# A change to a kernel

A Trainium2 kernel in raw Bass. Each change is traced through the code before it is run; then its result is given, and at the end why.

## The inputs

From the reference program:

~~~python
kernel_name = 'mk_hybrid_d1_jaxref_r8_b96e72'
~~~

The reference program's inputs, by name, type and shape:

~~~text
L0_attn_a_input_data: float32 [16, 256, 128]
L0_attn_a_qk: float32 [128, 128]
L0_attn_a_ov: float32 [128, 128]
L0_attn_b_ln1_g: float32 [128]
L0_attn_b_ln1_b: float32 [128]
L0_attn_b_w_in: float32 [128, 512]
L0_attn_b_w_conv: float32 [256, 4]
L0_attn_b_b_conv: float32 [256]
L0_attn_b_w_xproj: float32 [256, 96]
L0_attn_b_w_dt: float32 [64, 256]
L0_attn_b_b_dt: float32 [256]
L0_attn_b_A_log: float32 [256, 16]
L0_attn_b_Dp: float32 [256]
L0_attn_b_w_out: float32 [256, 128]
L0_attn_b_ln2_g: float32 [128]
L0_attn_b_ln2_b: float32 [128]
L0_attn_b_w_ff1: float32 [128, 512]
L0_attn_b_b_ff1: float32 [512]
L0_attn_b_w_ff2: float32 [512, 128]
L0_attn_b_b_ff2: float32 [128]
L0_ffn_Wg: float32 [128, 8]
L0_ffn_W1: float32 [8, 128, 256]
L0_ffn_W2: float32 [8, 256, 128]
~~~

## The kernel

This version passes the check below. Parts that the changes do not touch are left out, as marked.

~~~python
from contextlib import ExitStack
import concourse.bass as bass
from concourse import mybir
P = 128
ALU = mybir.AluOpType
ACT = mybir.ActivationFunctionType
AX = mybir.AxisListType.X
F32 = mybir.dt.float32
BF16 = mybir.dt.bfloat16
I32 = mybir.dt.int32
EPS = 1e-5
MASKED = -1e30
DIGITS = 15
class Chain:
    def __init__(self, eng, sem):
        self.eng, self.sem = eng, sem
        self.base, self.i, self.per, self.trips, self.k = 0, None, 0, 0, 0
    def loop(self, i, per, trips):
        self.base += self.k
        self.i, self.per, self.trips, self.k = i, per, trips, 0
    def end(self):
        assert self.k == self.per, (self.k, self.per)
        self.base += self.per * self.trips
        self.i, self.k = None, 0
    def step(self, ins):
        ins.then_inc(self.sem, 1)
        self.k += 1
    def wait(self):
        at = self.base + self.k
        self.eng.wait_ge(self.sem, at if self.i is None else self.i * self.per + at)
    def link(self, ins):
        self.step(ins)
        self.wait()
def hybrid_kernel(nc, x_in, qk, ov, ln1_g, ln1_b, w_in, w_conv, b_conv, w_xproj, w_dt, b_dt, A_log, Dp, w_out,
                  ln2_g, ln2_b, w_ff1, b_ff1, w_ff2, b_ff2, Wg, W1, W2, out, routed_in, routed_out):
    B, S, D = x_in.shape
    T = B * S
    NT = T // P
    E = Wg.shape[1]
    F = W1.shape[2]
    FC = F // P
    CAP = max(1, T // E)
    RT = (T + E * (P - 1)) // P
    DI, TAPS = w_conv.shape
    NB = DI // P
    N = A_log.shape[1]
    R = w_dt.shape[0]
    FF = w_ff1.shape[1]
    FFC = FF // P
    G = 512
    NG = T // G
    GT = G // P
    GB = G // S
    PAD = TAPS - 1
    SP_ = S + PAD
    BC3 = 3 * 2 * N
    assert NT * E == 256 and RT % 3 == 0 and BC3 == 96 and S == 2 * P
    with ExitStack() as ctx:
        def sb(name, shape, dt=F32):
            return ctx.enter_context(nc.sbuf_tensor(name, shape, dt))
        def sem(name):
            return ctx.enter_context(nc.semaphore(name))
        bank = [ctx.enter_context(nc.psum_tensor(f"bank{k}", [P, 512], F32)) for k in range(4)]
        decay_ps = ctx.enter_context(nc.psum_tensor("decay_ps", [P, 2, NB, G], F32))
        bank += [decay_ps[:, s, b, :] for s in range(2) for b in range(NB)]
        bank = [b[:, :] for b in bank]
        X = sb("X", [P, NT, D])
        r_delta = sb("r_delta", [P, NB, T])
        r_du = sb("r_du", [P, NB, T])
        r_xm = sb("r_xm", [P, NB, T])
        r_zs = sb("r_zs", [P, NB, T])
# ... lines 72 to 74 left out
        taps = r_du[:, 0, 0:TAPS * G].rearrange("p (k t) -> p k t", k=TAPS)
        conv_sum = r_du[:, 0, TAPS * G:(TAPS + 1) * G]
        XN = r_zs[:, 0, :].rearrange("p (j d) -> p j d", j=NT)
        Y = r_zs[:, 1, :].rearrange("p (j d) -> p j d", j=NT)
        XA = r_delta[:, 0, :].rearrange("p (j d) -> p j d", j=NT)
        early = r_delta[:, 1, :]
        mask, qk_s, ov_s = early[:, 0:S], early[:, S:S + D], early[:, S + D:S + 2 * D]
        wconv_row = early[0:1, 512:512 + TAPS * DI].rearrange("p (k c) -> p k c", k=TAPS)
        kcmp = early[:, 1536:1536 + RT * E].rearrange("p (k e) -> p k e", e=E)
        ktab = early[:, 1856:1856 + RT]
        e8 = early[:, 1984:2048].rearrange("p (k e) -> p k e", e=E)
        work = sb("work", [P, max(6144, 2048 + B * SP_)])
        def carve(at, *shape):
            n = 1
            for k in shape:
                n *= k
            names = " ".join("abcd"[:len(shape)])
            v = work[:, at:at + n]
            if len(shape) > 1:
                v = v.rearrange(f"p ({names}) -> p {names}", **dict(zip("abcd", shape)))
            return v
# ... lines 96 to 111 left out
        probT = carve(4096, 2, P)
        thr_row = carve(4352, P)
        reached = carve(4480, 3, 2, P)
        xin = carve(4096, 3, P)
        rxT = carve(4480, 3, P)
        W1x = carve(0, 3, F)
        rhT = carve(768, 3, F)
        ry = carve(1536, 3, P)
# ... lines 120 to 131 left out
        ident = sb("ident", [P, P])
# ... lines 133 to 136 left out
        resets = sb("resets", [P, E, NT])
        em8 = sb("em8", [P, E, NT])
        kk = sb("kk", [P, RT, E])
        etab = sb("etab", [P, RT // 3], I32)
        same_expert = sb("same_expert", [P, P], BF16)
        digits = sb("digits", [P, 3], I32)
        least_bits = sb("least_bits", [P, 1], I32)
# ... lines 144 to 149 left out
        pos = sb("pos", [P, NT], I32)
# ... lines 151 to 184 left out
        s_first_const = sem("s_first_const")
        s_const = sem("s_const")
        s_passed = sem("s_passed")
        s_zeros = sem("s_zeros")
        s_x = [sem(f"s_x{q}") for q in range(4)]
        s_attn_w = sem("s_attn_w")
        s_weights = sem("s_weights")
        s_experts = [sem(f"s_experts{n}") for n in range(2)]
        s_routed_clear = sem("s_routed_clear")
        v_chain, a_chain, g_chain = sem("v_chain"), sem("a_chain"), sem("g_chain")
        a_xn = sem("a_xn")
        a_xT_ps = sem("a_xT_ps")
# ... lines 197 to 209 left out
            def __init__(self, tag):
                self.xs = sem(f"{tag}_xs")
                self.ps = sem(f"{tag}_ps")
                self.xT = sem(f"{tag}_xT")
        class Ffn:
            def __init__(self, l):
# ... lines 216 to 223 left out
                self.flags = sem(f"f{l}_flags")
                self.counts = sem(f"f{l}_counts")
                self.routed = sem(f"f{l}_routed")
                self.scattered = sem(f"f{l}_scattered")
                self.loaded = sem(f"f{l}_loaded")
                self.x_ps = sem(f"f{l}_x_ps")
                self.x = sem(f"f{l}_x")
                self.h_ps = sem(f"f{l}_h_ps")
# ... lines 232 to 237 left out
        ffn = [Ffn(0), Ffn(1)]
# ... lines 239 to 277 left out
        out_tiles = out.rearrange("b (h p) d -> p (b h) d", p=P)
        def col(v, axis=1):
            return v.unsqueeze(axis)
        def over_tiles(v):
            return col(v, 2).broadcast_to([P, E, NT])
        def over_experts(v):
            return col(v, 1).broadcast_to([P, E, NT])
        def by_tile(v):
            return v.rearrange("p e j -> p j e")
        def tokens_of(g, n):
            return bass.ds(g * G + n // N * G, G)
        def rows(routed, i):
            return routed[bass.ds(i * (3 * P), 3 * P), :].rearrange("(k p) d -> p k d", p=P)
        def apart(eng, semaphore, value):
            eng.wait_ge(semaphore, value)
            eng.sem_inc(s_passed, 1)
        block = ctx.enter_context(nc.Block())
        N_WEIGHTS = 20
        FIRST = 1
        ATT_LOOP = (B - 4) // 2
        @block.sync
        def _(sp):
            for q in range(4):
                a, b = q * NT // 4, (q + 1) * NT // 4
                sp.dma_start(X[:, a:b, :], x_tiles[:, a:b, :]).then_inc(s_x[q], 16)
            sp.dma_start(qk_s[:, :], qk).then_inc(s_attn_w, 16)
            sp.dma_start(ov_s[:, :], ov).then_inc(s_attn_w, 16)
            def experts(n):
                sp.dma_start(W1s, W1.rearrange("e d f -> d e f")).then_inc(s_experts[n], 16)
                for c in range(FC):
                    sp.dma_start(W2s[:, :, c, :], W2[:, c * P:(c + 1) * P, :].rearrange("e p d -> p e d")).then_inc(
                        s_experts[n], 16)
            experts(0)
            def ld(dst, src):
                sp.dma_start(dst, src).then_inc(s_weights, 16)
            with nc.allow_non_contiguous_dma(reason="small weights"):
                ld(Wg_s[:, :], Wg)
                for v, w in ((g1, ln1_g), (b1, ln1_b), (g2, ln2_g), (b2, ln2_b)):
                    ld(v[:, :], w.rearrange("(p a) -> p a", a=1))
                ld(win_s[:, :], w_in)
                ld(wconv_row[0:1, :, :], w_conv.rearrange("(a c) k -> a k c", a=1))
                ld(wconv_s[:, :], w_conv[P:2 * P, :])
                ld(bconv_s[:, :], b_conv.rearrange("(b p) -> p b", p=P))
                ld(wx_s[:, :, :], w_xproj.rearrange("(b p) r -> p b r", p=P))
                ld(wdt_s[:, :], w_dt)
                ld(bdt_s[:, :], b_dt.rearrange("(b p) -> p b", p=P))
                ld(Aneg[:, :, :], A_log.rearrange("(b p) n -> p b n", p=P))
                ld(Dp_s[:, :], Dp.rearrange("(b p) -> p b", p=P))
                ld(wout_s[:, :, :], w_out.rearrange("(b p) d -> p b d", p=P))
                ld(wff1_s[:, :], w_ff1)
                ld(bff1_s[:, :], b_ff1.rearrange("(c p) -> p c", p=P))
                ld(wff2_s[:, :, :], w_ff2.rearrange("(c p) d -> p c d", p=P))
                ld(bff2_s[:, :], b_ff2.rearrange("(a d) -> a d", a=1).broadcast_to([P, D]))
            sp.wait_ge(s_zeros, 1)
            sp.dma_start(routed_in.rearrange("(k p) d -> p k d", p=P),
                         col(Y[:, 0, :]).broadcast_to([P, RT, D])).then_inc(s_routed_clear, 16)
            def routed_tiles(f):
                def store(i):
                    sp.wait_ge(f.y, i + 2)
                    sp.dma_start(rows(routed_out, i), ry).then_inc(f.stored, 16)
                sp.sem_inc(f.stored, 16)
                with sp.Fori(0, RT // 3) as i:
                    store(i)
            routed_tiles(ffn[0])
            sp.wait_ge(c_gated, NG + 1)
            experts(1)
            routed_tiles(ffn[1])
            for g in range(NG):
                a, b = g * GT, (g + 1) * GT
                sp.wait_ge(ffn[1].added, g + 1)
                sp.dma_start(out_tiles[:, a:b, :], X[:, a:b, :]).then_inc(s_out, 16)
            sp.wait_ge(s_out, 16 * NG)
        @block.gpsimd
        def _(pool):
            ch = Chain(pool, g_chain)
            pool.memset(Y[:, 0, :], 0.0).then_inc(s_zeros, 1)
            ch.step(pool.memset(ident[:, :], 0.0))
            ch.link(pool.memset(mask[:, :], 0.0))
            ch.step(pool.affine_select(out=ident[:, :], in_=ident[:, :], compare_op=ALU.not_equal, fill=1.0, base=0,
# ... lines 357 to 364 left out
            ch.step(pool.memset(ones_row[:, :], 1.0))
            ch.step(pool.memset(one_c[:, :], 1.0))
            ch.step(pool.iota(em8[:, :, :], [[1, E], [0, NT]], base=-E, channel_multiplier=0,
                              allow_small_or_imprecise_dtypes=True))
            ch.step(pool.memset(same_expert[:, :], 1.0))
            ch.step(pool.iota(digits[:, :], [[1, 3]], base=1, channel_multiplier=0))
            ch.link(pool.iota(kk[:, :, :], [[1, RT], [0, E]], base=0, channel_multiplier=0,
# ... lines 372 to 387 left out
            def convolve(g):
                pool.wait_ge(m_taps, g + 3)
                ch.link(pool.tensor_tensor(taps[:, 3], taps[:, 3], taps[:, 0], ALU.add))
                ch.link(pool.tensor_tensor(taps[:, 3], taps[:, 3], taps[:, 1], ALU.add))
                pool.tensor_tensor(conv_sum, taps[:, 3], taps[:, 2], ALU.add).then_inc(m_conv, 1)
            def routed(f, between=None):
                pool.wait_ge(f.routed, 1)
                pool.wait_ge(s_routed_clear, 16)
                pool.wait_ge(f.copied, NG + f.ahead)
                for j in range(NT):
                    pool.indirect_dma_start(out=routed_in, out_offset=bass.IndirectOffsetOnAxis(
                        ap=pos[:, j:j + 1], axis=0), in_=XN[:, j, :], in_offset=None,
                        bounds_check=RT * P - 1).then_inc(f.scattered, 16)
                pool.wait_ge(f.stored, 16 * (RT // 3 + 1))
                for j in range(NT):
                    pool.indirect_dma_start(out=Y[:, j, :], out_offset=None, in_=routed_out,
                                            in_offset=bass.IndirectOffsetOnAxis(ap=pos[:, j:j + 1], axis=0),
                                            bounds_check=RT * P - 1).then_inc(f.gathered[j // GT], 16)
                    if between is not None and j % GT == GT - 1 and j // GT >= CONV_LAG:
                        between(j // GT - CONV_LAG)
            CONV_LAG = 4
# ... lines 409 to 413 left out
            def softplus(i, s, last):
                at = bass.ds(i * (2 * G) + s * G, G)
                pool.wait_ge(m_soft, i * 2 + (s + 1))
                pool.tensor_tensor(delta[:, :, at], pos_part[s], ln_part[s], ALU.add).then_inc(m_delta, 1)
                if not last:
                    pool.wait_ge(m_delta, i * 2 + (s + 3))
                    pool.tensor_tensor(du[:, :, at], delta[:, :, at], xm[:, :, at], ALU.mult).then_inc(m_du, 1)
            with pool.Fori(0, NG // 2 - 1) as i:
                for s in range(2):
# ... lines 423 to 433 left out
            with pool.Fori(0, NG) as g:
                xt, xa = X[:, bass.ds(g * GT, GT), :], XA[:, bass.ds(g * GT, GT), :]
                pool.tensor_tensor(xt, xt, xa, ALU.add).then_inc(d_xa, 1)
                apart(pool, d_xa, g * 2 + 1)
                pool.tensor_tensor(xt, xt, col(bff2_s[:, :]).broadcast_to([P, GT, D]), ALU.add).then_inc(d_xa, 1)
            routed(ffn[1])
        @block.scalar
        def _(act):
            ch = Chain(act, a_chain)
            A = nc.scalar.activation
            act.preload_act_table(ACT.Exp)
            def attend(n, c=0):
                s = (n + c) % 2 if isinstance(n, int) else c % 2
                def has(k):
                    return not isinstance(n, int) or 0 <= n + c + k < B
# ... lines 449 to 454 left out
                if has(1):
                    act.wait_ge(a_uv_ps, n + (c + 2))
                    A(uv_a[:, 1 - s, 0:S], bank[3 - s][:, 0:S], ACT.Copy).then_inc(a_uv, 1)
                    A(uv_a[:, 1 - s, S:2 * S], bank[3 - s][:, S:2 * S], ACT.Copy)
            for n in range(-1, FIRST):
# ... lines 460 to 465 left out
            def normed_tokens(f):
                act.sem_inc(f.copied, 2)
                act.sem_inc(f.logits, 2)
                with act.Fori(0, NG // 2) as i:
                    for s in range(2):
                        apart(act, f.turn.xs, i * 2 + (s + 1))
                        A(XN[:, bass.ds(i * (2 * GT) + s * GT, GT), :], xs[:, s], ACT.Copy).then_inc(f.copied, 1)
                    for s in range(2):
                        act.wait_ge(f.logits, i * 2 + (s + 1))
                        act.wait_ge(f.turn.ps, i * 2 + (s + 3))
                        A(xsT[:, s], bank[s], ACT.Copy).then_inc(f.turn.xT, 1)
            def route_ffn(f):
                act.wait_ge(f.shifted, 1)
                A(pe, pe, ACT.Exp).then_inc(f.exps, 1)
                act.preload_act_table(ACT.Gelu)
                def load(i):
                    act.dma_start(xin, rows(routed_in, i)).then_inc(f.loaded, 16)
                def tiles(i):
                    for s in range(3):
                        act.wait_ge(f.h_ps, i * 3 + (s + 1))
                        A(rhT[:, s], bank[s][:, 0:F], ACT.Gelu).then_inc(f.h, 1)
                act.wait_ge(f.scattered, 16 * NT)
                load(0)
                with act.Fori(0, RT // 3 - 1) as i:
                    act.wait_ge(f.x_ps, i + 1)
                    load(i + 1)
                    tiles(i)
                tiles(RT // 3 - 1)
            normed_tokens(ffn[0])
            route_ffn(ffn[0])
            act.wait_ge(s_weights, 16 * (N_WEIGHTS - 1))
# ... lines 497 to 501 left out
            def second_block(g):
                apart(act, m_conv, g + 1)
                A(xm[:, 1, bass.ds(g * G, G)], conv_sum, ACT.Silu, bias=bconv_s[:, 1:2]).then_inc(m_x1, 1)
            def inner(g, first=False):
                at = bass.ds(g * G, G)
                if not first:
# ... lines 508 to 515 left out
                apart(act, m_xc_ps, g + 1)
                A(xm[:, 0, at], bank[2], ACT.Silu, bias=bconv_s[:, 0:1]).then_inc(m_xc, 1)
                apart(act, m_z_ps, g + 1)
                for b in range(NB):
# ... lines 520 to 542 left out
            with act.Fori(0, NG) as g:
                for n in range(N):
# ... lines 545 to 552 left out
                    act.wait_ge(c_hC, g * N + (n + 1))
                    A(C_bc[:, s], bank[3], ACT.Copy).then_inc(c_C_sb, 1)
            with act.Fori(0, NG // 2) as i:
                for s in range(2):
                    if s == 0:
                        act.wait_ge(c_gated, NG + 1)
                    apart(act, p_xa, i * 2 + (s + 1))
                    A(ygs[:, s], xm[:, :, bass.ds(i * (2 * G) + s * G, G)], ACT.Copy).then_inc(p_yg, 1)
                    for q in range(GT):
                        j = i * (2 * GT) + (s * GT + q)
# ... lines 563 to 567 left out
            def hidden(g):
                for c in range(FFC):
                    act.wait_ge(d_h_ps, g * FFC + (c + 1))
                    A(hT[:, c], bank[2 + c], ACT.Gelu_apprx_tanh, bias=bff1_s[:, c:c + 1]).then_inc(d_h, 1)
            def normed_group(g):
                apart(act, f.turn.xs, g + 1)
                A(XN[:, bass.ds(g * GT, GT), :], xs[:, 1], ACT.Copy).then_inc(f.copied, 1)
                act.wait_ge(f.logits, g + 1)
                act.wait_ge(f.turn.ps, g + 2)
                A(xsT[:, 1], bank[6], ACT.Copy).then_inc(f.turn.xT, 1)
# ... lines 578 to 586 left out
        def _(dve):
            V = nc.vector
            ch = Chain(dve, v_chain)
            FACTOR_STEPS = 18
# ... lines 591 to 611 left out
            def one(tile, j):
                return tile[:, bass.ds(j, 1), :].rearrange("p a d -> p (a d)")
            def tile_stats(tile, j):
                return V.bn_stats(one(stats, j), one(tile, j))
            def normed(dst, src, j, r, m):
                return V.tensor_scalar(dst, one(src, j), r[:, bass.ds(j, 1)], m[:, bass.ds(j, 1)], ALU.mult, ALU.add)
# ... lines 618 to 627 left out
                def has(k):
                    return not isinstance(n, int) or 0 <= n + c + k < B
# ... lines 630 to 670 left out
            def normed_tokens(f):
                norm_factors()
                with dve.Fori(0, NG // 2) as i:
                    for s in range(2):
                        dve.wait_ge(f.copied, i * 2 + (s + 1))
                        apart(dve, f.turn.ps, i * 2 + (s + 1))
                        for q in range(GT):
                            last = normed(xs[:, s, q, :], X, i * (2 * GT) + (s * GT + q), rs, nmr)
                        last.then_inc(f.turn.xs, 1)
            def route_ffn(f, n):
                logits = bank[7][:, 0:E * NT].rearrange("p (e j) -> p e j", e=E)
                dve.wait_ge(f.logits, NG + f.ahead)
                ch.link(V.tensor_reduce(tl, by_tile(logits), AX, ALU.max))
                V.tensor_tensor(pe, logits, over_experts(tl), ALU.subtract).then_inc(f.shifted, 1)
# ... lines 685 to 692 left out
                for k in range(DIGITS):
# ... lines 694 to 705 left out
                    if shift:
                        ch.link(V.scalar_tensor_tensor(out=cand[:, :], in0=digits[:, :], scalar=shift - 2,
                                                       in1=least_bits[:, :].broadcast_to([P, 3]),
                                                       op0=ALU.logical_shift_left, op1=ALU.bitwise_or))
                V.tensor_copy(thr_row, least_bits[:, :].bitcast(F32).broadcast_to([P, P])).then_inc(f.to_turn, 1)
                dve.wait_ge(f.turned, 2)
                thr = over_tiles(bank[4][:, 0:P].rearrange("p (e j) -> p e j", e=E)[:, :, 0])
# ... lines 713 to 716 left out
                least = flag_b[:, :, :]
                V.tensor_tensor(least, prob, thr, ALU.is_equal).then_inc(f.flags, 1)
                dve.wait_ge(f.counts, DIGITS + 1)
                ch.link(V.tensor_scalar(need, bank[3][:, 0:E], -1.0, float(CAP), ALU.mult, ALU.add))
                def before(n, dst):
                    within = bank[0][:, 0:E * NT].rearrange("p (e j) -> p e j", e=E)
                    totals = bank[1][:, 0:E * NT]
                    dve.wait_ge(f.counts, n)
                    flat = incl.rearrange("p e j -> p (e j)")
                    ch.link(V.tensor_tensor_scan(flat, resets[:, :, :].rearrange("p e j -> p (e j)"), totals, 0.0,
                                                 ALU.mult, ALU.add))
                    ch.link(V.tensor_tensor(dst, incl, within, ALU.add))
# ... lines 729 to 741 left out
                mine = flag_b[:, :, :]
                V.tensor_tensor(mine, em8[:, :, :], over_experts(tl), ALU.is_equal).then_inc(f.flags, 1)
                before(DIGITS + 3, fC)
                ch.link(V.tensor_scalar(e8i[:, :], incl[:, :, NT - 1], float(P - 1), None, ALU.add))
# ... lines 746 to 752 left out
                ch.link(V.tensor_tensor(fC, fC, mine, ALU.mult))
                with nc.allow_low_precision(reason="whole numbers"):
                    V.tensor_reduce(pos[:, :], by_tile(fC), AX, ALU.add).then_inc(f.routed, 1)
                ch.link(V.tensor_tensor(kcmp[:, :, :], col(e8[:, 3]).broadcast_to([P, RT, E]), kk[:, :, :], ALU.is_le))
                ch.link(V.tensor_reduce(ktab[:, :], kcmp[:, :, :], AX, ALU.add))
                ch.link(V.tensor_scalar(ktab[:, :], ktab[:, :], float(E - 1), None, ALU.min))
                three = ktab[:, :].rearrange("p (i s) -> p i s", s=3)
                ch.link(V.scalar_tensor_tensor(out=three[:, :, 1], in0=three[:, :, 2], scalar=float(E),
                                               in1=three[:, :, 1], op0=ALU.mult, op1=ALU.add))
                V.scalar_tensor_tensor(out=etab[:, :], in0=three[:, :, 1], scalar=float(E), in1=three[:, :, 0],
                                       op0=ALU.mult, op1=ALU.add).then_inc(f.routed, 1)
                def turned_tiles(i):
                    three = dve.value_load(etab[0:1, bass.ds(i, 1)], min_val=0, max_val=E ** 3 - 1)
                    who = [three % E, three // E % E, three // (E * E)]
                    dve.wait_ge(f.x_ps, i + 1)
                    V.tensor_copy(rxT, bank[6][:, 0:3 * P].rearrange("p (s t) -> p s t", s=3))
                    for s in range(3):
                        last = V.tensor_copy(W1x[:, s:s + 1], W1s[:, bass.ds(who[s], 1), :])
                    last.then_inc(f.x, 1)
                def tiles(i, more):
                    if more:
                        turned_tiles(i + 1)
                    dve.wait_ge(f.stored, i * 16 + 16)
                    dve.wait_ge(f.y_ps, i + 1)
                    V.tensor_copy(ry, bank[7][:, 0:3 * P].rearrange("p (s d) -> p s d", s=3)).then_inc(f.y, 1)
                dve.wait_ge(f.routed, 2)
                dve.wait_ge(s_experts[n], 16 * (1 + FC))
                turned_tiles(0)
# ... lines 781 to 783 left out
            def gathered_group(f, g):
                dve.wait_ge(f.gathered[g], 16 * GT)
                for j in range(g * GT, (g + 1) * GT):
                    ch.step(V.scalar_tensor_tensor(out=X[:, j, :], in0=Y[:, j, :], scalar=gate[:, j:j + 1],
                                                   in1=X[:, j, :], op0=ALU.mult, op1=ALU.add))
                ch.wait()
# ... lines 790 to 796 left out
            for b in range(NB):
                V.tensor_scalar(diagD[:, b, :], ident[:, :], Dp_s[:, b:b + 1], None, ALU.mult).then_inc(
                    s_weights_prep, 1)
            ch.link(V.memset(xaT[:, :, 0:PAD], 0.0))
            def joined(g):
                gathered_group(ffn[0], g)
                for j in range(g * GT, (g + 1) * GT):
                    ch.step(tile_stats(X, j))
                ch.wait()
            def factors(g, n):
                norm_factors(slice(g * GT, (g + n) * GT), n * GT, twice=True)
            def normed_group(g):
                for q in range(GT):
                    last = normed(xs[:, 0, q, :], X, g * GT + q, rs2, nmr2)
                last.then_inc(m_turn.xs, 1)
            def turned_group(g):
                dve.wait_ge(m_turn.ps, g + 1)
                V.tensor_scalar(xaT[:, g * GB:(g + 1) * GB, PAD:SP_], bank[0].rearrange("p (q t) -> p q t", q=GB),
                                g1[:, 0:1], b1[:, 0:1], ALU.mult, ALU.add).then_inc(m_turn.xT, 1)
# ... lines 816 to 843 left out
            def delta_x(g):
                at = bass.ds(g * G, G)
                dve.wait_ge(m_delta, g + 3)
                V.tensor_tensor(du[:, :, at], delta[:, :, at], xm[:, :, at], ALU.mult).then_inc(m_du, 1)
# ... lines 848 to 858 left out
            def times_B(g, n):
                m = g * N + n
                dve.wait_ge(c_h, m + 1)
                dve.wait_ge(c_B, m + 1)
                V.tensor_tensor(dBu[n % 2], du[:, :, tokens_of(g, n)], col(bank[2]).broadcast_to([P, NB, G]),
                                ALU.mult).then_inc(c_dBu, 1)
            def scan(g, n):
                m = g * N + n
                dve.wait_ge(c_dBu, m + 2)
                dve.wait_ge(c_decay, m + 1)
                dve.wait_ge(c_y, m + 1)
                V.tensor_tensor_scan(h[:, n % 4].rearrange("p b t -> p (b t)"),
                                     decay_ps[:, n % 2].rearrange("p b t -> p (b t)"),
                                     dBu[n % 2].rearrange("p b t -> p (b t)"), 0.0, ALU.mult, ALU.add).then_inc(c_h, 1)
            def gated(g):
                dve.wait_ge(c_y, g * N + (N + 4))
                at = tokens_of(g, 0)
                for b in range(NB):
                    last = V.tensor_tensor(xm[:, b, at], bank[b], zs[:, b, at], ALU.mult)
                last.then_inc(c_gated, 1)
# ... lines 879 to 910 left out
            def normed_group(g):
                for q in range(GT):
                    last = normed(xs[:, 0, q, :], XA, g * GT + q, rs, nmr)
                last.then_inc(d_turn.xs, 1)
            def turned_group(g):
                dve.wait_ge(d_turn.ps, g + 1)
                V.tensor_scalar(xsT[:, 0], bank[0], g2[:, 0:1], b2[:, 0:1], ALU.mult, ALU.add).then_inc(
                    d_turn.xT, 1)
# ... lines 919 to 953 left out
        def _(pe_):
# ... lines 955 to 961 left out
                def has(k):
                    return not isinstance(n, int) or 0 <= n + c + k < B
# ... lines 964 to 1002 left out
            def logits_of(j, xT):
                o = bank[7][:, 0:E * NT].rearrange("p (e j) -> p e j", e=E)[:, :, bass.ds(j, 1)]
                return mm(o.rearrange("p e a -> p (e a)"), xT, Wg_s[:, :], start=True, stop=True)
            def normed_tokens(f):
                pe_.sem_inc(f.turn.ps, 2)
                def turned_group(i, s):
                    pe_.wait_ge(f.turn.xs, i * 2 + (s + 1))
                    for q in range(GT):
                        last = tr(bank[s][:, q * P:(q + 1) * P], xs[:, s, q, :], ident[:, :])
                    last.then_inc(f.turn.ps, 1)
                def logits(i, s):
                    for q in range(GT):
                        last = logits_of(i * (2 * GT) + (s * GT + q), xsT[:, s, q * P:(q + 1) * P])
                    last.then_inc(f.logits, 1)
                for s in range(2):
                    turned_group(0, s)
                with pe_.Fori(0, NG // 2 - 1) as i:
                    for s in range(2):
                        pe_.wait_ge(f.turn.xT, i * 2 + (s + 1))
                        turned_group(i + 1, s)
                        logits(i, s)
                for s in range(2):
                    pe_.wait_ge(f.turn.xT, NG - 2 + (s + 1))
                    logits(NG // 2 - 1, s)
            def route_ffn(f, n):
                pe_.wait_ge(f.to_turn, 1)
                for h in range(2):
                    last = tr(bank[4][:, h * P:(h + 1) * P],
                              prob.rearrange("p e (j h) -> p h (e j)", h=2)[:, h], ident[:, :])
                last.then_inc(f.turned, 1)
                for k in range(DIGITS):
                    pe_.wait_ge(f.flags, k + 1)
                    mm(bank[3][:, 0:3], same_expert[:, :], n_reached[:, :], start=True, stop=True).then_inc(
                        f.counts, 1)
                pe_.wait_ge(f.to_turn, 2)
                tr(bank[4][:, 0:P], thr_row, ident[:, :]).then_inc(f.turned, 1)
                pe_.wait_ge(f.flags, DIGITS + 1)
                mm(bank[3][:, 0:E], ones_b[:, :], cnt_b[:, :], start=True, stop=True).then_inc(f.counts, 1)
                flags = flag_b[:, :, :].rearrange("p e j -> p (e j)")
                for n_flags in (DIGITS + 2, DIGITS + 3):
                    pe_.wait_ge(f.flags, n_flags)
                    mm(bank[0][:, 0:E * NT], not_before_b[:, :], flags, start=True, stop=True)
                    mm(bank[1][:, 0:E * NT], ones_b[:, :], flags, start=True, stop=True).then_inc(f.counts, 1)
                pe_.wait_ge(f.routed, 2)
                pe_.wait_ge(s_experts[n], 16 * (1 + FC))
                pe_.sem_inc(f.y, 1)
                def turned_tiles(i):
                    pe_.wait_ge(f.loaded, i * 16 + 16)
                    for s in range(3):
                        last = tr(bank[6][:, s * P:(s + 1) * P], xin[:, s, :], ident[:, :])
                    last.then_inc(f.x_ps, 1)
                def tiles(i, more):
                    pe_.wait_ge(f.x, i + 1)
                    for s in range(3):
                        for c in range(FC):
                            last = mm(bank[s][:, c * P:(c + 1) * P], W1x[:, s, c * P:(c + 1) * P], rxT[:, s],
                                      start=True, stop=True)
                        last.then_inc(f.h_ps, 1)
                    if more:
                        turned_tiles(i + 1)
                    three = pe_.value_load(etab[0:1, bass.ds(i, 1)], min_val=0, max_val=E ** 3 - 1)
                    who = [three % E, three // E % E, three // (E * E)]
                    pe_.wait_ge(f.y, i + 1)
                    for s in range(3):
                        pe_.wait_ge(f.h, i * 3 + (s + 1))
                        for c in range(FC):
                            last = mm(bank[7][:, s * P:(s + 1) * P], rhT[:, s, c * P:(c + 1) * P],
                                      W2s[:, bass.ds(who[s], 1), c, :].rearrange("p a d -> p (a d)"),
                                      start=(c == 0), stop=(c == FC - 1))
                    last.then_inc(f.y_ps, 1)
                turned_tiles(0)
                with pe_.Fori(0, RT // 3 - 1) as i:
                    tiles(i, True)
                tiles(RT // 3 - 1, False)
                pe_.wait_ge(f.y, RT // 3 + 1)
            normed_tokens(ffn[0])
            route_ffn(ffn[0], 0)
# ... lines 1080 to 1084 left out
            def turned_group(turn, g):
                pe_.wait_ge(turn.xs, g + 1)
                for q in range(GT):
                    last = tr(bank[0][:, q * P:(q + 1) * P], xs[:, 0, q, :], ident[:, :])
                last.then_inc(turn.ps, 1)
            pe_.sem_inc(m_xc, 1)
            pe_.sem_inc(m_z, 1)
            def in_proj(g, more):
                seqs = bass.ds(g * GB, GB)
                pe_.wait_ge(m_turn.xT, g + 1)
                pe_.wait_ge(m_taps, g + 2)
                mm(bank[3], win_s[:, P:2 * P], xaT[:, seqs, PAD:SP_], start=True, stop=True).then_inc(m_x1_ps, 1)
                pe_.wait_ge(m_xc, g + 1)
                for k in range(TAPS):
# ... lines 1099 to 1115 left out
            def project(i, s):
                at = bass.ds(i * (2 * G) + s * G, G)
                pe_.wait_ge(m_x1, i * 2 + (s + 1))
                pe_.wait_ge(m_bc_read, i * 2 + (s + 1))
                for b in range(NB):
                    last = mm(bank[s][0:R + 2 * N, :], wx_s[:, b, :], xm[:, b, at], start=(b == 0),
                              stop=(b == NB - 1))
                last.then_inc(m_dt_ps, 1)
            def to_raw(i, s):
                pe_.wait_ge(m_z, NG + 1)
                pe_.wait_ge(m_dt, i * 2 + (s + 1))
                pe_.wait_ge(m_raw, i * 2 + (s + 1))
                for b in range(NB):
                    last = mm(bank[4 + 2 * s + b], wdt_s[:, b * P:(b + 1) * P], dtT[0:R, s], start=True, stop=True)
                last.then_inc(m_raw_ps, 1)
            def projections(i, more):
                project(i, 1)
                to_raw(i, 0)
                if more:
                    project(i + 1, 0)
                to_raw(i, 1)
# ... lines 1137 to 1143 left out
            def pick_B(g, n):
                pe_.wait_ge(c_dBu, g * N + (n + 1))
                mm(bank[2], pick[:, n % N, :], bc_parts[:, tokens_of(g, n)], start=True, stop=True).then_inc(c_B, 1)
            def pick_C(g, n):
                if n > 0:
                    pe_.wait_ge(c_C_sb, g * N + n)
                mm(bank[3], pick[:, N + n % N, :], bc_parts[:, tokens_of(g, n)], start=True, stop=True).then_inc(
                    c_C, 1)
            def start_sum(g):
                pe_.wait_ge(c_gated, g + 1)
                for b in range(NB):
                    mm(bank[b], diagD[:, b, :], xm[:, b, tokens_of(g, 0)], start=True, stop=False)
            def sum_state(g, n):
                pe_.wait_ge(c_hC, g * N + (n + 3))
                for b in range(NB):
                    last = mm(bank[b], ident[:, :], h[:, n % 4, b, :], start=False, stop=(n == N - 1))
                last.then_inc(c_y, 1)
            def states(g, n, picked):
                if n == 2:
                    start_sum(g)
                first = 2 <= n < 10
                if not first and n >= 2:
                    sum_state(g, n - 2)
                if n + 2 < picked:
                    pick_B(g, n + 2)
                if n + 1 < picked:
                    pick_C(g, n + 1)
                if first:
                    sum_state(g, n - 2)
# ... lines 1173 to 1192 left out
            pe_.sem_inc(d_x, 1)
            def dense(g, more, behind):
                pe_.wait_ge(d_turn.xT, g + 1)
                for c in range(FFC):
# ... lines 1197 to 1212 left out
            def normed_group(g):
                pe_.wait_ge(ffn[1].turn.xs, g + 1)
                for q in range(GT):
                    last = tr(bank[6][:, q * P:(q + 1) * P], xs[:, 1, q, :], ident[:, :])
                last.then_inc(ffn[1].turn.ps, 1)
            def logits(g):
                pe_.wait_ge(ffn[1].turn.xT, g + 1)
                for q in range(GT):
                    last = logits_of(g * GT + q, xsT[:, 1, q * P:(q + 1) * P])
                last.then_inc(ffn[1].logits, 1)
            pe_.sem_inc(ffn[1].turn.ps, 1)
            turned_group(d_turn, 0)
# ... lines 1225 to 1233 left out
_INS = ["L0_attn_a_input_data", "L0_attn_a_qk", "L0_attn_a_ov", "L0_attn_b_ln1_g", "L0_attn_b_ln1_b",
# ... lines 1235 to 1238 left out
def kernel(**inputs):
# ... lines 1240 to 1244 left out
    arrays, args = {}, []
    for name in _INS:
        a = _np.ascontiguousarray(inputs[name])
        arrays[f"in_{name}"] = a
        args.append(nc.dram_tensor(f"in_{name}", a.shape, _mybir.dt.from_np(a.dtype), kind="ExternalInput").ap())
    shape = inputs["L0_attn_a_input_data"].shape
    tokens, experts = shape[0] * shape[1], inputs["L0_ffn_Wg"].shape[1]
    rows = (tokens + experts * (P - 1)) // P * P
    args.append(nc.dram_tensor("out_0", shape, _mybir.dt.float32, kind="ExternalOutput").ap())
    for name in ("routed_in", "routed_out"):
        args.append(nc.dram_tensor(name, (rows, shape[2]), _mybir.dt.float32, kind="Internal").ap())
    hybrid_kernel(nc, *args)
    r = _run(nc, [arrays], core_ids=[0])
    return r.results[0]["out_0"]
~~~

## The check

Each version is built for the chip and then run in the instruction-level simulator with its race detector on. The run must end, and the outputs must be finite and agree with the reference within bounds. A version can fail by a data race, a semaphore race, a deadlock, NaN or inf, wrong values, a read of memory that it has not written, or a refusal by the build. The simulator fills memory that was never written with NaN and refuses most reads of bytes that still belong to an earlier tile.

## Change 1, to the kernel above

~~~diff
--- before.py
+++ after.py
@@ -32,7 +32,7 @@
         self.step(ins)
         self.wait()
 def hybrid_kernel(nc, x_in, qk, ov, ln1_g, ln1_b, w_in, w_conv, b_conv, w_xproj, w_dt, b_dt, A_log, Dp, w_out,
-                  ln2_g, ln2_b, w_ff1, b_ff1, w_ff2, b_ff2, Wg, W1, W2, out, routed_in, routed_out):
+                  ln2_g, ln2_b, w_ff1, b_ff1, w_ff2, b_ff2, Wg, W1, W2, out, normed_rows, routed_out):
     B, S, D = x_in.shape
     T = B * S
     NT = T // P
@@ -54,7 +54,7 @@
     PAD = TAPS - 1
     SP_ = S + PAD
     BC3 = 3 * 2 * N
-    assert NT * E == 256 and RT % 3 == 0 and BC3 == 96 and S == 2 * P
+    assert NT * E == 256 and RT % 6 == 3 and BC3 == 96 and S == 2 * P
     with ExitStack() as ctx:
         def sb(name, shape, dt=F32):
             return ctx.enter_context(nc.sbuf_tensor(name, shape, dt))
@@ -75,6 +75,10 @@
         taps = r_du[:, 0, 0:TAPS * G].rearrange("p (k t) -> p k t", k=TAPS)
         conv_sum = r_du[:, 0, TAPS * G:(TAPS + 1) * G]
         XN = r_zs[:, 0, :].rearrange("p (j d) -> p j d", j=NT)
+        hot_place = r_zs[:, 0, 0:NT * P // 2].bitcast(BF16).rearrange("p (j s) -> p j s", j=NT)
+        hot_tile = r_zs[:, 0, NT * P // 2:(P + RT) * NT // 2].bitcast(BF16).rearrange("p (j k) -> p j k", j=NT)
+        tile_ids = r_zs[:, 0, (P + RT) * NT // 2:(P + 3 * RT) * NT // 2].bitcast(BF16).rearrange(
+            "p (j c k) -> p j c k", j=NT, c=2)
         Y = r_zs[:, 1, :].rearrange("p (j d) -> p j d", j=NT)
         XA = r_delta[:, 0, :].rearrange("p (j d) -> p j d", j=NT)
         early = r_delta[:, 1, :]
@@ -112,8 +116,12 @@
         probT = carve(4096, 2, P)
         thr_row = carve(4352, P)
         reached = carve(4480, 3, 2, P)
-        xin = carve(4096, 3, P)
-        rxT = carve(4480, 3, P)
+        xin = carve(4096, 2, 3, P)
+        rxT = carve(4864, 3, P)
+        place = carve(3872, NT).bitcast(I32)
+        tile_no = carve(3904, NT).bitcast(I32)
+        tile_f = carve(3936, NT)
+        place_b = carve(3968, NT // 2).bitcast(BF16)
         W1x = carve(0, 3, F)
         rhT = carve(768, 3, F)
         ry = carve(1536, 3, P)
@@ -137,6 +145,10 @@
         resets = sb("resets", [P, E, NT])
         em8 = sb("em8", [P, E, NT])
         kk = sb("kk", [P, RT, E])
+        source = sb("source", [P, RT], I32)
+        places = sb("places", [P, P], BF16)
+        tiles_j = sb("tiles_j", [P, NT], BF16)
+        rows_p = sb("rows_p", [P, 1])
         etab = sb("etab", [P, RT // 3], I32)
         same_expert = sb("same_expert", [P, P], BF16)
         digits = sb("digits", [P, 3], I32)
@@ -185,12 +197,10 @@
         s_first_const = sem("s_first_const")
         s_const = sem("s_const")
         s_passed = sem("s_passed")
-        s_zeros = sem("s_zeros")
         s_x = [sem(f"s_x{q}") for q in range(4)]
         s_attn_w = sem("s_attn_w")
         s_weights = sem("s_weights")
         s_experts = [sem(f"s_experts{n}") for n in range(2)]
-        s_routed_clear = sem("s_routed_clear")
         v_chain, a_chain, g_chain = sem("v_chain"), sem("a_chain"), sem("g_chain")
         a_xn = sem("a_xn")
         a_xT_ps = sem("a_xT_ps")
@@ -224,8 +234,13 @@
                 self.flags = sem(f"f{l}_flags")
                 self.counts = sem(f"f{l}_counts")
                 self.routed = sem(f"f{l}_routed")
-                self.scattered = sem(f"f{l}_scattered")
-                self.loaded = sem(f"f{l}_loaded")
+                self.kept = sem(f"f{l}_kept")
+                self.hot_tile = sem(f"f{l}_hot_tile")
+                self.tile_ids = sem(f"f{l}_tile_ids")
+                self.hot_place = sem(f"f{l}_hot_place")
+                self.source_ps = sem(f"f{l}_source_ps")
+                self.source = sem(f"f{l}_source")
+                self.loaded = [sem(f"f{l}_loaded{u}") for u in range(2)]
                 self.x_ps = sem(f"f{l}_x_ps")
                 self.x = sem(f"f{l}_x")
                 self.h_ps = sem(f"f{l}_h_ps")
@@ -328,9 +343,9 @@
                 ld(bff1_s[:, :], b_ff1.rearrange("(c p) -> p c", p=P))
                 ld(wff2_s[:, :, :], w_ff2.rearrange("(c p) d -> p c d", p=P))
                 ld(bff2_s[:, :], b_ff2.rearrange("(a d) -> a d", a=1).broadcast_to([P, D]))
-            sp.wait_ge(s_zeros, 1)
-            sp.dma_start(routed_in.rearrange("(k p) d -> p k d", p=P),
-                         col(Y[:, 0, :]).broadcast_to([P, RT, D])).then_inc(s_routed_clear, 16)
+            def keep_normed(f):
+                sp.wait_ge(f.copied, NG + f.ahead)
+                sp.dma_start(normed_rows.rearrange("(j p) d -> p j d", p=P), XN).then_inc(f.kept, 16)
             def routed_tiles(f):
                 def store(i):
                     sp.wait_ge(f.y, i + 2)
@@ -338,9 +353,11 @@
                 sp.sem_inc(f.stored, 16)
                 with sp.Fori(0, RT // 3) as i:
                     store(i)
+            keep_normed(ffn[0])
             routed_tiles(ffn[0])
             sp.wait_ge(c_gated, NG + 1)
             experts(1)
+            keep_normed(ffn[1])
             routed_tiles(ffn[1])
             for g in range(NG):
                 a, b = g * GT, (g + 1) * GT
@@ -350,7 +367,6 @@
         @block.gpsimd
         def _(pool):
             ch = Chain(pool, g_chain)
-            pool.memset(Y[:, 0, :], 0.0).then_inc(s_zeros, 1)
             ch.step(pool.memset(ident[:, :], 0.0))
             ch.link(pool.memset(mask[:, :], 0.0))
             ch.step(pool.affine_select(out=ident[:, :], in_=ident[:, :], compare_op=ALU.not_equal, fill=1.0, base=0,
@@ -365,6 +381,12 @@
             ch.step(pool.memset(ones_row[:, :], 1.0))
             ch.step(pool.memset(one_c[:, :], 1.0))
             ch.step(pool.iota(em8[:, :, :], [[1, E], [0, NT]], base=-E, channel_multiplier=0,
+                              allow_small_or_imprecise_dtypes=True))
+            ch.step(pool.iota(places[:, :], [[1, P]], base=0, channel_multiplier=0,
+                              allow_small_or_imprecise_dtypes=True))
+            ch.step(pool.iota(tiles_j[:, :], [[1, NT]], base=0, channel_multiplier=0,
+                              allow_small_or_imprecise_dtypes=True))
+            ch.step(pool.iota(rows_p[:, :], [[0, 1]], base=0, channel_multiplier=1,
                               allow_small_or_imprecise_dtypes=True))
             ch.step(pool.memset(same_expert[:, :], 1.0))
             ch.step(pool.iota(digits[:, :], [[1, 3]], base=1, channel_multiplier=0))
@@ -391,13 +413,16 @@
                 ch.link(pool.tensor_tensor(taps[:, 3], taps[:, 3], taps[:, 1], ALU.add))
                 pool.tensor_tensor(conv_sum, taps[:, 3], taps[:, 2], ALU.add).then_inc(m_conv, 1)
             def routed(f, between=None):
-                pool.wait_ge(f.routed, 1)
-                pool.wait_ge(s_routed_clear, 16)
-                pool.wait_ge(f.copied, NG + f.ahead)
-                for j in range(NT):
-                    pool.indirect_dma_start(out=routed_in, out_offset=bass.IndirectOffsetOnAxis(
-                        ap=pos[:, j:j + 1], axis=0), in_=XN[:, j, :], in_offset=None,
-                        bounds_check=RT * P - 1).then_inc(f.scattered, 16)
+                pool.wait_ge(f.source, 1)
+                pool.wait_ge(f.kept, 16)
+                for i in range(RT // 3):
+                    if i > 1:
+                        pool.wait_ge(f.x_ps, i - 1)
+                    for s in range(3):
+                        k = i * 3 + s
+                        pool.indirect_dma_start(out=xin[:, i % 2, s, :], out_offset=None, in_=normed_rows,
+                                                in_offset=bass.IndirectOffsetOnAxis(ap=source[:, k:k + 1], axis=0),
+                                                bounds_check=T - 1).then_inc(f.loaded[i % 2], 16)
                 pool.wait_ge(f.stored, 16 * (RT // 3 + 1))
                 for j in range(NT):
                     pool.indirect_dma_start(out=Y[:, j, :], out_offset=None, in_=routed_out,
@@ -477,20 +502,15 @@
             def route_ffn(f):
                 act.wait_ge(f.shifted, 1)
                 A(pe, pe, ACT.Exp).then_inc(f.exps, 1)
+                act.wait_ge(f.hot_tile, 1)
+                A(tile_ids[:, :, 0, :], hot_tile, ACT.Copy, scale=rows_p[:, 0:1]).then_inc(f.tile_ids, 1)
                 act.preload_act_table(ACT.Gelu)
-                def load(i):
-                    act.dma_start(xin, rows(routed_in, i)).then_inc(f.loaded, 16)
                 def tiles(i):
                     for s in range(3):
                         act.wait_ge(f.h_ps, i * 3 + (s + 1))
                         A(rhT[:, s], bank[s][:, 0:F], ACT.Gelu).then_inc(f.h, 1)
-                act.wait_ge(f.scattered, 16 * NT)
-                load(0)
-                with act.Fori(0, RT // 3 - 1) as i:
-                    act.wait_ge(f.x_ps, i + 1)
-                    load(i + 1)
+                with act.Fori(0, RT // 3) as i:
                     tiles(i)
-                tiles(RT // 3 - 1)
             normed_tokens(ffn[0])
             route_ffn(ffn[0])
             act.wait_ge(s_weights, 16 * (N_WEIGHTS - 1))
@@ -753,6 +773,22 @@
                 ch.link(V.tensor_tensor(fC, fC, mine, ALU.mult))
                 with nc.allow_low_precision(reason="whole numbers"):
                     V.tensor_reduce(pos[:, :], by_tile(fC), AX, ALU.add).then_inc(f.routed, 1)
+                dve.wait_ge(f.routed, 1)
+                ch.step(V.tensor_scalar(place, pos[:, :], P - 1, None, ALU.bitwise_and))
+                ch.link(V.tensor_scalar(tile_no, pos[:, :], P.bit_length() - 1, None, ALU.logical_shift_right))
+                ch.step(V.tensor_copy(place_b, place))
+                ch.link(V.tensor_copy(tile_f, tile_no))
+                dve.wait_ge(f.kept, 16)
+                V.tensor_tensor(hot_tile, col(kk[:, :, 0]).broadcast_to([P, NT, RT]),
+                                col(tile_f, 2).broadcast_to([P, NT, RT]), ALU.is_equal).then_inc(f.hot_tile, 1)
+                dve.wait_ge(f.hot_tile, 1)
+                ch.step(V.tensor_tensor(tile_ids[:, :, 1, :], hot_tile, col(tiles_j[:, :], 2).broadcast_to([P, NT, RT]),
+                                        ALU.mult))
+                for q in range(4):
+                    at = slice(q * NT // 4, (q + 1) * NT // 4)
+                    V.tensor_tensor(hot_place[:, at], col(places[:, :]).broadcast_to([P, NT // 4, P]),
+                                    col(place_b[:, at], 2).broadcast_to([P, NT // 4, P]),
+                                    ALU.is_equal).then_inc(f.hot_place, 1)
                 ch.link(V.tensor_tensor(kcmp[:, :, :], col(e8[:, 3]).broadcast_to([P, RT, E]), kk[:, :, :], ALU.is_le))
                 ch.link(V.tensor_reduce(ktab[:, :], kcmp[:, :, :], AX, ALU.add))
                 ch.link(V.tensor_scalar(ktab[:, :], ktab[:, :], float(E - 1), None, ALU.min))
@@ -761,6 +797,10 @@
                                                in1=three[:, :, 1], op0=ALU.mult, op1=ALU.add))
                 V.scalar_tensor_tensor(out=etab[:, :], in0=three[:, :, 1], scalar=float(E), in1=three[:, :, 0],
                                        op0=ALU.mult, op1=ALU.add).then_inc(f.routed, 1)
+                dve.wait_ge(f.routed, 2)
+                dve.wait_ge(f.source_ps, 1)
+                ch.link(V.tensor_scalar(ktab[:, :], bank[2][:, RT:2 * RT], float(P), None, ALU.mult))
+                V.tensor_tensor(source[:, :], ktab[:, :], bank[2][:, 0:RT], ALU.add).then_inc(f.source, 1)
                 def turned_tiles(i):
                     three = dve.value_load(etab[0:1, bass.ds(i, 1)], min_val=0, max_val=E ** 3 - 1)
                     who = [three % E, three // E % E, three // (E * E)]
@@ -1043,15 +1083,23 @@
                     pe_.wait_ge(f.flags, n_flags)
                     mm(bank[0][:, 0:E * NT], not_before_b[:, :], flags, start=True, stop=True)
                     mm(bank[1][:, 0:E * NT], ones_b[:, :], flags, start=True, stop=True).then_inc(f.counts, 1)
+                pe_.wait_ge(f.tile_ids, 1)
+                for j in range(NT):
+                    if j % (NT // 4) == 0:
+                        pe_.wait_ge(f.hot_place, j * 4 // NT + 1)
+                    last = mm(bank[2][:, 0:2 * RT], hot_place[:, j, :], tile_ids[:, j].rearrange("p c k -> p (c k)"),
+                              start=(j == 0), stop=(j == NT - 1))
+                last.then_inc(f.source_ps, 1)
                 pe_.wait_ge(f.routed, 2)
                 pe_.wait_ge(s_experts[n], 16 * (1 + FC))
                 pe_.sem_inc(f.y, 1)
-                def turned_tiles(i):
-                    pe_.wait_ge(f.loaded, i * 16 + 16)
+                def turned_tiles(m, u):
+                    pe_.wait_ge(f.loaded[u], m * 48 + 48)
                     for s in range(3):
-                        last = tr(bank[6][:, s * P:(s + 1) * P], xin[:, s, :], ident[:, :])
+                        last = tr(bank[6][:, s * P:(s + 1) * P], xin[:, u, s, :], ident[:, :])
                     last.then_inc(f.x_ps, 1)
-                def tiles(i, more):
+                def tiles(m, u, more=True):
+                    i = m * 2 + u
                     pe_.wait_ge(f.x, i + 1)
                     for s in range(3):
                         for c in range(FC):
@@ -1059,7 +1107,7 @@
                                       start=True, stop=True)
                         last.then_inc(f.h_ps, 1)
                     if more:
-                        turned_tiles(i + 1)
+                        turned_tiles(m + u, 1 - u)
                     three = pe_.value_load(etab[0:1, bass.ds(i, 1)], min_val=0, max_val=E ** 3 - 1)
                     who = [three % E, three // E % E, three // (E * E)]
                     pe_.wait_ge(f.y, i + 1)
@@ -1070,10 +1118,11 @@
                                       W2s[:, bass.ds(who[s], 1), c, :].rearrange("p a d -> p (a d)"),
                                       start=(c == 0), stop=(c == FC - 1))
                     last.then_inc(f.y_ps, 1)
-                turned_tiles(0)
-                with pe_.Fori(0, RT // 3 - 1) as i:
-                    tiles(i, True)
-                tiles(RT // 3 - 1, False)
+                turned_tiles(0, 0)
+                with pe_.Fori(0, RT // 6) as m:
+                    for u in range(2):
+                        tiles(m, u)
+                tiles(RT // 6, 0, more=False)
                 pe_.wait_ge(f.y, RT // 3 + 1)
             normed_tokens(ffn[0])
             route_ffn(ffn[0], 0)
@@ -1251,8 +1300,8 @@
     tokens, experts = shape[0] * shape[1], inputs["L0_ffn_Wg"].shape[1]
     rows = (tokens + experts * (P - 1)) // P * P
     args.append(nc.dram_tensor("out_0", shape, _mybir.dt.float32, kind="ExternalOutput").ap())
-    for name in ("routed_in", "routed_out"):
-        args.append(nc.dram_tensor(name, (rows, shape[2]), _mybir.dt.float32, kind="Internal").ap())
+    for name, n in (("normed_rows", tokens), ("routed_out", rows)):
+        args.append(nc.dram_tensor(name, (n, shape[2]), _mybir.dt.float32, kind="Internal").ap())
     hybrid_kernel(nc, *args)
     r = _run(nc, [arrays], core_ids=[0])
     return r.results[0]["out_0"]
~~~

### Trace

1. The diff, hunk by hunk.
- The signature and `kernel` swap DRAM `routed_in` for `normed_rows`, with `tokens` rows. The assert becomes `RT % 6 == 3`.
- `hot_place`, `hot_tile`, `tile_ids` become bf16 views of `r_zs[:, 0]`, which is also `XN`.
- Carves: `xin` gets two slots, `rxT` moves to 4864, and `place`, `tile_no`, `tile_f`, `place_b` sit at 3872 to 3984.
- New SBUF: `source`, `places`, `tiles_j`, `rows_p`.
- Semaphores: `s_zeros`, `s_routed_clear`, `scattered` go; `kept`, `hot_tile`, `tile_ids`, `hot_place`, `source_ps`, `source` come, and `loaded` becomes a pair.
- SP: the clear of `routed_in` goes, `keep_normed` comes. Pool: the memset of Y goes, three iotas come, and gathers into `xin` replace the scatters.
- ACT: a scaled Copy into `tile_ids` comes; its loads go.
- DVE: tables, then `source` from bank 2. PE: 32 matmuls into bank 2 and a loop unrolled by two.

2. Shapes. `e8` holds 64 elements per partition and `NT * E == 256`; E = 8 and NT = 32 give T = 4096, RT = (4096+1016)//128 = 39, and 39 % 6 = 3. `kcmp` then needs 312 of its 320 columns before `ktab`. `rhT` at 768 after `W1x` of 3F gives F = 256, FC = 2. NG = 8, D = 128.

3. Do the views fit? `hot_place` takes floats 0..2048, or 4096 bf16 = 32*128. `hot_tile` takes 2048..2672, 1248 bf16 = 32*39. `tile_ids` takes 2672..3920, 2496 bf16 = 32*2*39. All end below 4096, so Y at `r_zs[:, 1]` is untouched.

4. Can the tables overwrite XN too early? SP waits `f.copied, NG + f.ahead`, the old scatter's threshold, then stores XN and increments `kept` by 16. DVE has `dve.wait_ge(f.kept, 16)` before `hot_tile`, and everything else in the region follows that on DVE or follows `hot_tile` on ACT. A full 16 on a single DMA means that all its data has moved. That one wait covers both the store's read and ACT's older writes.

5. Arithmetic. Token (p, j) has `pos`; `place` = pos & 127, and `tile_no` shifts by `P.bit_length() - 1` = 7. `kk[:, :, 0]` is k, so `hot_tile` is one at k = tile_no. `tile_ids` holds p in half 0 (scale `rows_p`, channel_multiplier 1) and j in half 1. The matmul sum over p and j puts row p into column k and j into column 39+k, at output partition = place. `source` = 128*j + p matches `"(j p) d -> p j d"`. Values up to 127 and 31 are exact in bf16. Can dropped tokens collide? RT is sized for all T tokens, and `mine` is selected from `em8`; the lines forming `tl` are left out, but the old scatter needed the same unique positions. An empty place gives source 0, a real row, so no unwritten data enters `xin`.

6. Is half 1 of `tile_ids` visible to PE? The multiply increments only `v_chain`; PE waits on `f.tile_ids` (ACT, half 0) and `f.hot_place` ≥ 1, from the next DVE instruction. The Trainium skill states that VectorE's queue is strict FIFO, and that on DVE the next op does not start until the pipe empties; its caveat concerns a following DVE reader, not a consumer waiting on the later op's completion. The kernel also relies on this pattern in `last.then_inc(f.x, 1)` after the copy to `rxT`. ACT and DVE write disjoint 78-byte runs. The multiply's own read of `hot_tile` follows `dve.wait_ge(f.hot_tile, 1)`.

7. DVE read-after-write elsewhere: `pos` is followed by a wait on `f.routed` 1; `place`/`tile_no` end in a link; `place_b`/`tile_f` end in a link. `ktab` is rewritten after `f.routed` 2, so `etab` has finished reading it, and a link precedes `source`. Each of those two instructions has one PSUM operand.

8. Bank 2: 78 fp32 columns fit, start at j = 0, stop at j = 31. Next PE writer of bank 2 is `tiles` at s = 2, after `f.x` ≥ 1, which DVE signals in `turned_tiles(0)`, after its bank 2 reads. Earlier readers precede the logits, shift and `hot_tile` chain; parts of `attend` and `dense` are left out.

9. `xin` slots. Pool at i ≥ 2 waits `x_ps` ≥ i-1. Tile 2 into slot 0 needs x_ps 1, given by tile 0's transposes. Tile 7 needs 6, given by tile 5. Tile 12 needs 11, given by tile 10. Each slot's semaphore gains 48 per tile, with reuse ordered behind the previous wait, so a partial count cannot be borrowed.

10. PE loop. `turned_tiles(0, 0)` waits 48. m = 0, u = 0 calls (0, 1), waiting `loaded[1]` 48; u = 1 calls (1, 0), waiting `loaded[0]` 96. m = 3: tile 6 calls (3, 1), 192. m = 5, u = 1 calls (6, 0), 336, and slot 0 receives 7*48 = 336. `tiles(6, 0, more=False)` is tile 12. ACT's `Fori(0, RT // 3)` serves the same 13.

11. Carve overlap. `xin` 4096..4864 and `rxT` 4864..5248 cover `probT`, `thr_row`, `reached`, whose uses end before `source` is signalled. `place` and its neighbours overlap possibly unseen carves (lines 96 to 111 and 120 to 131 are left out); `fC` is dead once `pos` is done and flags were awaited through `counts`.

12. Waits lost. ACT's `x_ps` and `scattered` waits guarded only its loads. Rewriting `rhT` still follows `h_ps`, which PE issues after the prior tile's second matmul. Pool's `f.routed` wait is implied by `f.source`, so `pos` is ready for the final gathers. The `copied` wait moved to SP. No printed line still uses the zeros.

13. Cycle? The chain is kept, hot_tile, tile_ids and hot_place, source_ps, source, loaded, x_ps. PE runs the matmuls before awaiting `loaded`; DVE issues `hot_place` and `etab` before `source_ps`; ACT awaits `hot_tile` before Gelu. SP does `keep_normed` before the stores in each layer. No cycle appears. Layer 1's rewrite of `normed_rows` follows SP's last layer 0 store, which depends on every gather.

14. Constants and rules. `rows_p` on ACT is ordered through DVE's `hot_tile`; DVE reads `kk`, made after the new iotas with the link that covers them; the exact `s_const` waits are left out. A `[P,1]` pointer scale is an ACTIVATE operand that the Trainium skill allows; iota to bf16 carries its flag. Growth is 480 bytes per partition and a net ten semaphores; neither total can be formed.

15. Forecast: no fault found, so a pass is expected. The riskiest access is the tables written over XN, closed by `dve.wait_ge(f.kept, 16)`; residual doubt lies in the scaled Copy and the unseen carves.

Verdict before the run: it passes the check (chance of passing: 79 in 100).

### Result

The version passed the check.

## Why change 1 passed

A near version failed with a data race:

~~~text
RaceCondition: Single-core race (core 0)
WRITE(r_delta) without proper synchronization with prior op READ(r_delta) which is DVE instruction #466, but this WRITE is only synchronized with DVE instructions through #465.
Prior Instruction I-2307 : DVE TensorScalarPtr wait:S[v_chain]>=232 out=[dt.int32@etab_set:[[13, 128], [1, 13]]] in=[dt.float32@r_delta_set+5953:[[8192, 128], [3, 13]], 8, dt.float32@r_delta_set+5952:[[8192, 128], [3, 13]]] op0=AluOpType.mult reverse0=False op1=AluOpType.add reverse1=False apply_transpose=False is_tensor_scalar_addr=False is_scalar_tensor_tensor=True is_tensor_tensor_scan=False negate_second_output=False  update:S[f0_routed]++1
[cut]
~~~

From that version to this one:

~~~diff
--- before.py
+++ after.py
@@ -798,4 +798,5 @@
                 V.scalar_tensor_tensor(out=etab[:, :], in0=three[:, :, 1], scalar=float(E), in1=three[:, :, 0],
                                        op0=ALU.mult, op1=ALU.add).then_inc(f.routed, 1)
+                dve.wait_ge(f.routed, 2)
                 dve.wait_ge(f.source_ps, 1)
                 ch.link(V.tensor_scalar(ktab[:, :], bank[2][:, RT:2 * RT], float(P), None, ALU.mult))
~~~

The line that the near version lacks is `dve.wait_ge(f.routed, 2)`, ahead of the reuse of `ktab` as scratch. Just before it, the `scalar_tensor_tensor` that forms `etab` reads `ktab` and increments only `f.routed`. `ch.link(V.tensor_scalar(ktab[:, :], bank[2][:, RT:2 * RT], ...))` then overwrites all 39 columns.

`dve.wait_ge(f.source_ps, 1)` cannot replace that wait. PE issues the bank 2 matmuls after `f.tile_ids` and `f.hot_place`, and before its own `pe_.wait_ge(f.routed, 2)`, so `source_ps` proves nothing about `etab`.

The near version differs by that one line. Its message names the pair's reader, DVE #466: output `etab_set`, inputs at `r_delta_set+5953` and `+5952`. With T = 4096, `early` starts at 4096 and `ktab` at 4096 + 1856 = 5952. The write was synchronized only through #465; the part of the message shown does not print the write, but the `ktab` rewrite is the only DVE write to `r_delta` between `etab` and the later `dve.wait_ge(f.routed, 2)` that both versions keep, and the repair stands ahead of it. The rule follows the message: a write by a compute instruction over bytes that an earlier compute instruction of the same engine, here DVE, reads needs a wait or an explicit drain that covers that read.

The overlay on `XN` holds through `dve.wait_ge(f.kept, 16)`, since the Trainium skill's DMA page says the full 16 means all data landed.

The trace in hindsight. The forecast was right. Step 7 decided it: it puts the rewrite of `ktab` "after `f.routed` 2", which is the line the near version lacks. Step 15 ranks the tables over `XN` as riskiest instead; that is a ranking, and its closing line is sound. Step 6 cites only part of its source: the VectorE page adds that a next op that is not held starts earlier, so for half 1 of `tile_ids` it is the pass, in the simulator, that settles the order. Recounted: RT = 39, 13 tiles, views ending at 3920, 480 bytes, net ten semaphores, waits 48, 96, 192 and 336 all hold. Step 2 inferred E = 8 from thin evidence; the message's scalar 8, 13 triples and row of 8192 agree. Steps 5, 8, 11 and 14 leaned partly on left-out lines; the pass settles for the simulator the carve overlaps, bank 2's earlier users, the constants' order and the scaled Copy. The chip was not run.

To carry over. When a change reuses a buffer as scratch on the engine that last read it, check that a wait or an explicit drain covers that last read itself; of the reusing engine's own work, a semaphore returned by another engine covers only what that engine had waited for.
